# A change to a kernel

A Trainium2 kernel in Tile for eight cores. Each change is traced through the code before it is run; then its result is given, and at the end why.

## The inputs

From the reference program:

~~~python
kernel_name = 'mk_conv_preact_d2_conv_nhwc256_r2_d50e73'
~~~

The reference program's inputs, by name, type and shape, before any split over the cores:

~~~text
x: bfloat16 [32, 56, 56, 128]
L0_conv_qkv_weight: bfloat16 [384, 128]
L0_conv_qkv_bias: bfloat16 [384]
L0_conv_proj_weight: bfloat16 [128, 128]
L0_conv_proj_bias: bfloat16 [128]
L0_conv_rel_pos_table: bfloat16 [169, 8]
L1_conv_w: bfloat16 [3, 3, 128, 128]
L1_conv_pruning_mask: bfloat16 [1152, 128]
~~~

## The kernel

This version passes the check below.

~~~python
import ml_dtypes
import numpy as np
from concourse import bass, mybir
from concourse.libnrt import PhysicalAddress
from concourse.replica_groups import get_dma_mask_from_physical, logical_to_physical_core_id
BF = mybir.dt.bfloat16
F32 = mybir.dt.float32
ACTF = mybir.ActivationFunctionType
ALU = mybir.AluOpType
NI = 4
SC = 2.0 ** 20
LIM = (2.0 ** 66, 2.0 ** 14, 2.0 ** 12 * SC)
def input_shard_spec():
    return {"x": (("core_a", "core_b", "hbm"), None, None, None)}
def _consts():
    even = np.zeros((128, 2), np.float32)
    for p in range(128):
        even[p, (p // 16) % 2] = 1.0
    avg = np.zeros((128, 128), np.float32)
    for p in range(128):
        g = p // 4
        avg[p, 4 * g:4 * g + 4] = 0.25
    mask = np.zeros((128, 2, 4, 49), np.float32)
    lab = lambda i, last: (1 if i < 4 else 2) if last else 0
    for var in range(2):
        for pair in range(4):
            for w in range(2):
                wj = 2 * pair + w
                l = np.array([3 * lab(r, var == 1) + lab(c, wj == 7) for r in range(7) for c in range(7)])
                mask[64 * w:64 * w + 49, var, pair, :] = np.where(l[:, None] != l[None, :], -100.0, 0.0)
    ones = np.zeros((128, 2, 32), np.float32)
    ones[:, 0, :16] = 1.0 / SC
    ones[:, 1, 16:] = 1.0 / SC
    sel = np.zeros((85, 128), np.float32)
    for w in range(2):
        for m in range(49):
            sel[(6 - m // 7) * 13 + 6 - m % 7, 64 * w + m] = 1.0
    hm = np.zeros((128, 8), np.float32)
    for p in range(128):
        hm[p, p // 16] = 1.0
    even = np.concatenate([even, hm], 1)
    return even, avg, mask.reshape(128, -1), ones.reshape(128, -1), sel
def kernel(tc, ins, outs):
    nc = tc.nc
    out = outs[0]
    x = ins["x"]
    V, S, T, G, SP = nc.vector, nc.scalar, nc.tensor, nc.gpsimd, nc.sync
    even, avg_, mask_, ones_, sel_ = _consts()
    cb_d = nc.inline_tensor(np.concatenate([np.eye(128, dtype=np.float32), ones_, mask_], 1).astype(ml_dtypes.bfloat16), name="c_bf")
    cf_d = nc.inline_tensor(np.concatenate([avg_, even], 1).astype(np.float32), name="c_f")
    mn_d = nc.inline_tensor(np.stack([mask_.reshape(128, 2, 4, 49)[64 * w:64 * w + 49, v, p] for v in range(2) for w, p in ((0, 0), (1, 3))], 1).reshape(49, -1).astype(ml_dtypes.bfloat16), name="c_mn")
    land2 = [nc.dram_tensor(f"land2_{i}", (8, 7, 112, 512), BF) for i in range(NI)]
    sel_d = nc.inline_tensor(sel_.astype(ml_dtypes.bfloat16), name="c_sel")
    chunks = [(i, b0, b1) for i in range(2) for b0, b1 in ((0, 2), (2, 4), (4, 6), (6, 7))] + [(2, b, b + 1) for b in range(7)] + [(3, b, b + 1) for b in range(7)]
    land = [nc.dram_tensor(f"land{k}", (8, b1 - b0, 112, 512), BF) for k, (i, b0, b1) in enumerate(chunks) if i < 2 or (i == 2 and b0 < 3)]
    WORD = [7, 0, 1, 2, 3, 4, 5, 6]
    NB = 8 * NI
    from contextlib import ExitStack
    ctx = ExitStack()
    with ctx:
        cst = ctx.enter_context(tc.tile_pool(name="cst", bufs=1))
        wk = ctx.enter_context(tc.tile_pool(name="wk", bufs=2))
        sm = ctx.enter_context(tc.tile_pool(name="sm", bufs=4))
        ps_s = ctx.enter_context(tc.tile_pool(name="ps_s", bufs=1, space=bass.MemoryType.PSUM))
        ps_o = ctx.enter_context(tc.tile_pool(name="ps_o", bufs=1, space=bass.MemoryType.PSUM))
        ps_m = ctx.enter_context(tc.tile_pool(name="ps_m", bufs=2, space=bass.MemoryType.PSUM))
        sps = [ps_s.tile([128, 2, 512], F32, name=f"sp{h}") for h in range(2)]
        for t in sps:
            V.memset(t[:], 0.0)
        mm = lambda: ps_m.tile([128, 512], F32, name="mm")
        xT = [cst.tile([128, 3136], BF, name=f"xT{i}") for i in range(NI)]
        NXW = 4
        xw = [cst.tile([128, 8, 64], BF, name=f"xw{i}") for i in range(NXW)]
        x1 = xT
        xh = [cst.tile([128, 58, 60], BF, name=f"xh{i}") for i in range(2)]
        ob = [cst.tile([112, 7, 512], BF, name=f"ob{i}") for i in range(2)] * 2
        vE = [cst.tile([128, 4, 4, 32], BF, name=f"vE{i}") for i in range(3)]
        vO = [cst.tile([128, 4, 4, 32], BF, name=f"vO{i}") for i in range(3)]
        lsb = {k: cst.tile([112, 7, 512], BF, name=f"lsb{k}") for k, (i, b0, b1) in enumerate(chunks) if i == 3 or (i == 2 and b0 >= 3)}
        cb = cst.tile([128, 128 + 64 + 392], BF, name="cb")
        cf = cst.tile([128, 138], F32, name="cf")
        pT0 = cst.tile([128, 128], BF, name="pT0")
        wT = cst.tile([128, 384], BF, name="wT")
        pT = cst.tile([128, 128], BF, name="pT")
        tabr = cst.tile([85, 85, 8], BF, name="tabr")
        selb = cst.tile([85, 128], BF, name="selb")
        qkvb = cst.tile([128, 3], BF, name="qkvb")
        prb = cst.tile([128, 1], BF, name="prb")
        w_s = cst.tile([128, 9, 128], BF, name="w_s")
        m_s = cst.tile([128, 9, 128], BF, name="m_s")
        kw = cst.tile([128, 9, 128], BF, name="kw")
        epst = cst.tile([128, 1], F32, name="epst")
        tiny = cst.tile([128, 1], F32, name="tiny")
        accs = cst.tile([128, 98], F32, name="accs")
        mine = cst.tile([128, 16], F32, name="mine")
        every = cst.tile([128, 8, 16], F32, name="every")
        flag = cst.tile([1, 1], mybir.dt.int32, name="flag")
        brelN = cst.tile([49, 8, 49], BF, name="brelN")
        maskN = cst.tile([49, 4, 49], BF, name="maskN")
        onesf = cst.tile([128, 128], F32, name="onesf")
        for r0, r1 in ((0, 32), (32, 56)):
            SP.dma_start_transpose(out=xT[0][:, 56 * r0:56 * r1], in_=x[0, r0:r1].rearrange("r c h -> (r c) h"))
        S.dma_start(out=cf[:], in_=cf_d[:])
        S.dma_start(out=cb[:], in_=cb_d[:])
        S.dma_start(out=selb[:], in_=sel_d[:])
        tt = ins["L0_conv_rel_pos_table"][:, :]
        S.dma_start(out=tabr[:].rearrange("p k h -> p (k h)"), in_=bass.AP(tensor=tt.tensor, offset=tt.offset, ap=[[8, 85], [1, 680]]))
        S.preload_act_table_set("natural_log_exp_and_others")
        G.dma_start(out=qkvb[:], in_=ins["L0_conv_qkv_bias"].rearrange("(t p) -> p t", p=128))
        G.dma_start(out=prb[:], in_=ins["L0_conv_proj_bias"].rearrange("(p t) -> p t", t=1))
        SP.dma_start_transpose(out=wT[:], in_=ins["L0_conv_qkv_weight"][:, :])
        SP.dma_start_transpose(out=pT0[:], in_=ins["L0_conv_proj_weight"][:, :])
        for i in range(1, NI):
            SP.dma_start_transpose(out=xT[i][:, :], in_=x[i].rearrange("r c h -> (r c) h"))
        SP.dma_start(out=w_s[:], in_=ins["L1_conv_w"].rearrange("a b i o -> i (a b) o"))
        SP.dma_start(out=m_s[:], in_=ins["L1_conv_pruning_mask"].rearrange("(t i) o -> i t o", i=128))
        V.memset(epst[:], 1e-5)
        V.memset(tiny[:], 2.0 ** -58)
        V.memset(accs[:], 0.0)
        for t in xw:
            V.memset(t[:], 0.0)
        for t in vE + vO:
            V.memset(t[:], 0.0)
        ident = cb[:, 0:128]
        onesb = cb[:, 128:192].rearrange("p (a b) -> p a b", a=2)
        maskt = cb[:, 192:584].rearrange("p (a b c) -> p a b c", a=2, b=4)
        avg = cf[:, 0:128]
        evm = cf[:, 128:130]
        hmk = cf[:, 130:138]
        biasT = cst.tile([128, 2, 4, 4, 2, 49], BF, name="biasT")
        brel = cst.tile([128, 8, 49], BF, name="brel")
        def bias_setup():
            V.tensor_scalar(out=pT[:], in0=pT0[:], scalar1=1.0 / SC, scalar2=None, op0=ALU.mult)
            pbias = mm()
            T.matmul(pbias[:, :392].rearrange("p (h r c) -> p h r c", h=8, r=7), selb[:],
                     bass.AP(tensor=tabr[:].tensor, offset=tabr[:].offset, ap=[list(tabr[:].ap[0]), [1, 8], [104, 7], [8, 7]]), start=True, stop=True)
            S.copy(out=brel[:].rearrange("p h n -> p (h n)"), in_=pbias[:, :392])
        def bias_var(var):
            for par in range(2):
                G.tensor_tensor(out=biasT[:, var, :, :, par, :], in0=maskt[:, var].unsqueeze(1).to_broadcast([128, 4, 4, 49]),
                                in1=brel[:, par::2, :].unsqueeze(2).to_broadcast([128, 4, 4, 49]), op=ALU.add)
        def bias_exp(var):
            bv = biasT[:, var].rearrange("p a b c d -> p (a b c d)")
            S.activation(out=bv, in_=bv, func=ACTF.Exp, accum_out=accs[:, 64 + var:65 + var])
        sc9 = cst.tile([128, 128], F32, name="sc9")
        scb = cst.tile([128, 128], BF, name="scb")
        def conv_w1():
            G.memset(onesf[:], 1.0 / 1152.0)
            for t in xh:
                G.memset(t[:, 0, :], 0.0)
                G.memset(t[:, 57, :], 0.0)
                G.memset(t[:, 1:57, 0:2], 0.0)
                G.memset(t[:, 1:57, 58:60], 0.0)
            V.tensor_reduce(out=sc9[:], in_=w_s[:].rearrange("p t o -> p o t"), axis=mybir.AxisListType.X, op=ALU.add, apply_absolute_value=True)
            S.activation(out=kw[:], in_=w_s[:], func=ACTF.Sign)
        def conv_w2():
            pss = mm()
            T.matmul(pss[:, :128], onesf[:], sc9[:], start=True, stop=True)
            V.tensor_copy(out=scb[:], in_=pss[:, :128])
        def conv_w3():
            V.tensor_tensor(out=kw[:], in0=kw[:], in1=m_s[:], op=ALU.mult)
            V.tensor_tensor(out=kw[:], in0=kw[:], in1=scb[:].unsqueeze(1).to_broadcast([128, 9, 128]), op=ALU.mult)
        stt = {}
        def bn_piece(key, src, k):
            if key not in stt:
                stt[key] = sm.tile([128, 7, 6], F32, name="st" + key[0], tag="st" + key[0])
            V.bn_stats(out=stt[key][:, k, :], in_=src[:, 448 * k:448 * k + 448])
        def bn_fin(key):
            mv = sm.tile([128, 2], F32, name="mv")
            V.bn_aggr(out=mv[:], in_=stt[key][:])
            me = sm.tile([128, 2], F32, name="me")
            V.tensor_copy(out=me[:, 0:1], in_=mv[:, 0:1])
            V.scalar_tensor_tensor(out=me[:, 1:2], in0=mv[:, 0:1], scalar=mv[:, 0:1], in1=mv[:, 1:2], op0=ALU.mult, op1=ALU.add)
            return me
        def gstat(me):
            pg = mm()
            T.matmul(pg[:, 0:2], avg, me[:], start=True, stop=True)
            gm = sm.tile([128, 2], F32, name="gm")
            V.tensor_copy(out=gm[:], in_=pg[:, 0:2])
            nm2 = sm.tile([128, 1], F32, name="nm2")
            V.tensor_scalar(out=nm2[:], in0=gm[:, 0:1], scalar1=gm[:, 0:1], scalar2=-1.0, op0=ALU.mult, op1=ALU.mult)
            V.tensor_scalar(out=nm2[:], in0=nm2[:], scalar1=gm[:, 1:2], scalar2=0.0, op0=ALU.add, op1=ALU.max)
            rs = sm.tile([128, 1], F32, name="rs")
            S.activation(out=rs[:], in_=nm2[:], func=ACTF.Ln, bias=epst[:])
            S.activation(out=rs[:], in_=rs[:], func=ACTF.Exp, scale=-0.5)
            return gm, rs
        def hilo(src, name):
            t = sm.tile([128, 2], BF, name=name)
            V.tensor_copy(out=t[:, 0:1], in_=src)
            V.tensor_tensor(out=t[:, 1:2], in0=src, in1=t[:, 0:1], op=ALU.subtract)
            return t
        prm, wfs = {}, {}
        tmp = {}
        def prep_a(i):
            tmp[i] = bn_fin("a%d" % i)
        def prep_b(i):
            tmp[i] = gstat(tmp[i])
        def prep_b2(i):
            gm, rs = tmp[i]
            wf = cst.tile([128, 384], BF, name=f"wf{i % 2}", tag=f"wf{i % 2}")
            V.tensor_scalar(out=wf[:, 0:128], in0=wT[:, 0:128], scalar1=rs[:], scalar2=0.25, op0=ALU.mult, op1=ALU.mult)
            V.tensor_scalar(out=wf[:, 128:384], in0=wT[:, 128:384], scalar1=rs[:], scalar2=None, op0=ALU.mult)
            wfs[i] = wf
            tmp[i] = (wf, hilo(gm[:, 0:1], "mh"))
        def prep_c(i):
            wf, mh = tmp[i]
            pq = mm()
            T.matmul(pq[:, 0:2], wf[:, 0:128], mh[:], start=True, stop=True)
            T.matmul(pq[:, 2:4], wf[:, 256:384], mh[:], start=True, stop=True)
            pc = sm.tile([128, 4], F32, name="pc")
            V.tensor_copy(out=pc[:], in_=pq[:, 0:4])
            tmp[i] = (wf, pc)
        def prep_c2(i):
            wf, pc = tmp[i]
            qb = sm.tile([128, 1], F32, name="qb")
            V.scalar_tensor_tensor(out=qb[:], in0=qkvb[:, 0:1], scalar=0.25, in1=pc[:, 0:1], op0=ALU.mult, op1=ALU.subtract)
            V.tensor_tensor(out=qb[:], in0=qb[:], in1=pc[:, 1:2], op=ALU.subtract)
            pb = sm.tile([128, 1], F32, name="pb")
            prm[i] = (wf, qb, pb)
        def prep_c3(i):
            wf, pc = tmp[i]
            vb = sm.tile([128, 1], F32, name="vb")
            V.scalar_tensor_tensor(out=vb[:], in0=qkvb[:, 2:3], scalar=pc[:, 2:3], in1=pc[:, 3:4], op0=ALU.subtract, op1=ALU.subtract)
            tmp[i] = hilo(vb[:], "vh")
        def prep_d(i):
            pp = mm()
            T.matmul(pp[:, 0:2], pT[:], tmp[i][:], start=True, stop=True)
            pb = prm[i][2]
            V.tensor_reduce(out=pb[:], in_=pp[:, 0:2], axis=mybir.AxisListType.X, op=ALU.add)
            V.scalar_tensor_tensor(out=pb[:], in0=pb[:], scalar=SC, in1=prb[:], op0=ALU.mult, op1=ALU.add)
        qes, kts, ptd, ond, lts = {}, {}, {}, {}, {}
        def xwin(n):
            i, wi = n // 8, WORD[n % 8]
            d = xw[n % NXW][:, :, 0:49].rearrange("p w (r c) -> p w r c", r=7)
            s = xT[i][:].rearrange("p (r c) -> p r c", r=56)
            rows = [(0, 7, 7 * wi + 3)] if wi < 7 else [(0, 4, 52), (4, 7, 0)]
            for r0, r1, a in rows:
                sr = s[:, a:a + r1 - r0]
                G.tensor_copy(out=d[:, 0:7, r0:r1], in_=sr[:, :, 3:52].rearrange("p r (w c) -> p w r c", c=7))
                G.tensor_copy(out=d[:, 7, r0:r1, 0:4], in_=sr[:, :, 52:56])
                G.tensor_copy(out=d[:, 7, r0:r1, 4:7], in_=sr[:, :, 0:3])
        def stage_q(n):
            wf, qb, pb = prm[n // 8]
            pq = sps[0][:, 0, :]
            T.matmul(pq[:, :392].rearrange("p (w n) -> p w n", w=8), wf[:, 0:128], xw[n % NXW][:, :, 0:49], start=True, stop=True)
            qe = wk.tile([128, 2, 392], BF, name="qe")
            V.scalar_tensor_tensor(out=qe[:], in0=pq[:, :392].unsqueeze(1).to_broadcast([128, 2, 392]), scalar=qb[:],
                                   in1=evm.unsqueeze(2).to_broadcast([128, 2, 392]), op0=ALU.add, op1=ALU.mult)
            qes[n] = qe
        def stage_k(n):
            wf = wfs[n // 8]
            pk = sps[1][:, 0, :]
            T.matmul(pk[:, :392].rearrange("p (w n) -> p w n", w=8), wf[:, 128:256], xw[n % NXW][:, :, 0:49], start=True, stop=True)
            kt = wk.tile([128, 392], BF, name="kt")
            S.copy(out=kt[:], in_=pk[:, :392])
            kts[n] = kt
        def stage_v(n):
            wf = wfs[n // 8]
            pv = mm()
            for pr in range(4):
                T.matmul(pv[:, pr * 128:(pr + 1) * 128], xw[n % NXW][:, 2 * pr:2 * pr + 2, :].rearrange("p a s -> p (a s)"), wf[:, 256:384], start=True, stop=True)
            ve, vo = vE[n % 3], vO[n % 3]
            pvv = pv[:].rearrange("p (a q d) -> p a q d", q=2, d=16)
            cp = S.copy
            cp(out=ve[:].rearrange("p a h e -> p (a h) e")[:, :, 0:16], in_=pvv[:, :, 0, :])
            cp(out=vo[:].rearrange("p a h e -> p (a h) e")[:, :, 16:32], in_=pvv[:, :, 1, :])
        def stage_s(n):
            qe, kt = qes[n], kts[n]
            for pr in range(4):
                for hp in range(4):
                    for w in range(2):
                        wn = 2 * pr + w
                        T.matmul(sps[hp // 2][64 * w:64 * w + 49, hp % 2, pr * 98:(pr + 1) * 98].rearrange("p (a n) -> p a n", a=2), kt[32 * hp:32 * hp + 32, wn * 49:wn * 49 + 49],
                                 qe[32 * hp:32 * hp + 32, :, wn * 49:wn * 49 + 49], start=True, stop=True, skip_group_check=True)
        def stage_x(n, half):
            sp = sps[half]
            pe = wk.tile([128, 2, 4, 2, 49], BF, name="pe", bufs=3)
            S.activation(out=pe[:113].rearrange("p h a b c -> p h (a b c)"), in_=sp[:113, :, :392], func=ACTF.Exp, accum_out=accs[:113, 2 * n + half:2 * n + half + 1])
            ptd[n, half] = pe
        def mult(n, half, pr=(0, 4), eng=None):
            var = 1 if WORD[n % 8] == 7 else 0
            if pr[0] == 0:
                ptd[n, half] = ptd[n, half], wk.tile([128, 2, 4, 2, 49], BF, name="pt", bufs=5)
            pe, pt = ptd[n, half]
            f = (lambda t: t.rearrange("p h a b c -> p (h a b c)")) if pr == (0, 4) else (lambda t: t[:, :, pr[0]:pr[1]].rearrange("p h a b c -> p h (a b c)"))
            if eng is None:
                eng = V if n == NB - 1 or (half and n not in cv and (n % 2 == 0 or n > 9)) else G
            eng.tensor_tensor(out=f(pt[:113]), in0=f(pe[:113]), in1=f(biasT[:113, var, 2 * half:2 * half + 2]), op=ALU.mult)
            if pr[1] == 4:
                ptd[n, half] = pt
        def stage_o(n, od=None):
            ve, vo = vE[n % 3], vO[n % 3]
            od = ps_o.tile([128, 2, 512], F32, name="od") if od is None else od
            for par in range(2):
                for hp in range(4):
                    for w in range(2):
                        T.matmul(od[32 * hp:32 * hp + 32, w, 256:452].rearrange("p (a n) -> p a n", a=4), onesb[64 * w:64 * w + 49, par, :],
                                 ptd[n, hp // 2][64 * w:64 * w + 49, hp % 2, :, par, :], start=(par == 0), stop=(par == 1), skip_group_check=True)
            for pr in range(4):
                for par in range(2):
                    for hp in range(4):
                        for w in range(2):
                            T.matmul(od[32 * hp:32 * hp + 32, w, pr * 49:pr * 49 + 49], (ve, vo)[par][64 * w:64 * w + 49, pr, hp, :],
                                     ptd[n, hp // 2][64 * w:64 * w + 49, hp % 2, pr, par, :], start=(par == 0), stop=(par == 1), skip_group_check=True)
            lts[n] = od
        def stage_ln(n):
            od = lts[n]
            lt = wk.tile([128, 2, 196], F32, name="lt")
            S.activation(out=lt[:], in_=od[:, :, 256:452], func=ACTF.Ln, bias=tiny[:])
            lts[n] = (lt, od)
        def stage_e(n):
            if type(lts[n]) is not tuple:
                stage_ln(n)
            lt, od = lts[n]
            S.activation(out=lt[:], in_=lt[:], func=ACTF.Exp, scale=-1.0, accum_out=accs[:, 66 + n:67 + n])
        def stage_n(n):
            lt, od = lts.pop(n)
            on = wk.tile([128, 8, 49], BF, name="on")
            V.tensor_tensor(out=on[:].rearrange("p (a w) n -> p w a n", w=2), in0=od[:, :, 0:196].rearrange("p w (a n) -> p w a n", a=4),
                            in1=lt[:].rearrange("p w (a n) -> p w a n", a=4), op=ALU.mult)
            ond[n] = on
        pjs = {}
        def stage_p(n, add=True):
            pj = mm()
            pv = pj[:, :392].rearrange("p (r c) -> p r c", r=7)
            ov = ond[n][:].rearrange("p w (r c) -> p w r c", r=7)
            T.matmul(pv[:, :, 3:52].rearrange("p r (w c) -> p r w c", c=7), pT[:], ov[:, 0:7].rearrange("p w r c -> p r w c"), start=True, stop=True)
            T.matmul(pv[:, :, 52:56], pT[:], ov[:, 7, :, 0:4], start=True, stop=True)
            T.matmul(pv[:, :, 0:3], pT[:], ov[:, 7, :, 4:7], start=True, stop=True)
            pjs[n] = pj
            if add:
                x1_add(n)
        def x1_add(n):
            i, wi = n // 8, WORD[n % 8]
            pb, pj = prm[i][2], pjs.pop(n)
            for r0, r1, d in [(0, 7, 7 * wi + 3)] if wi < 7 else [(0, 4, 52), (4, 7, 0)]:
                sl = slice(56 * d, 56 * (d + r1 - r0))
                V.scalar_tensor_tensor(out=x1[i][:, sl], in0=pj[:, 56 * r0:56 * r1], scalar=pb[:], in1=xT[i][:, sl], op0=ALU.add, op1=ALU.add)
        def stage_bn(n):
            i, wi = n // 8, WORD[n % 8]
            if n % 8 == 0:
                stt["b%d" % i] = sm.tile([128, 9, 6], F32, name="stb", tag="stb")
            for k, r0, r1 in [(wi, 7 * wi + 3, 7 * wi + 10)] if wi < 7 else [(7, 52, 56), (8, 0, 3)]:
                V.bn_stats(out=stt["b%d" % i][:, k, :], in_=x1[i][:, 56 * r0:56 * r1])
        def gn2_a(i):
            tmp["g", i] = bn_fin("b%d" % i)
        def gn2_b(i):
            tmp["g", i] = gstat(tmp["g", i])
        def gn2_c(i, parts=((0, 18), (18, 56))):
            gm, rs = tmp["g", i]
            nb = sm.tile([128, 1], F32, name="nb")
            V.tensor_scalar(out=nb[:], in0=gm[:, 0:1], scalar1=rs[:], scalar2=-1.0, op0=ALU.mult, op1=ALU.mult)
            for r0, r1 in parts:
                V.tensor_scalar(out=xh[xsel[i]][:, 1 + r0:1 + r1, 2:58], in0=x1[i][:, 56 * r0:56 * r1].rearrange("p (r c) -> p r c", c=56), scalar1=rs[:], scalar2=nb[:], op0=ALU.mult, op1=ALU.add)
        ys, pcs, xsel = {}, {}, [0, 1, 0, 1]
        def conv1(i, b, t0=0, t1=9, bank=None):
            if t0 == 0:
                pcs[i, b] = mm() if bank is None else bank
            pc = pcs[i, b]
            h = xh[xsel[i]]
            for t in range(t0, t1):
                T.matmul(pc[:, :448].rearrange("p (r c) -> p r c", r=8), kw[:, t, :], h[:, 8 * b + t // 3:8 * b + t // 3 + 8, 1 + t % 3:57 + t % 3], start=(t == 0), stop=(t == 8))
        def conv_add(i, b):
            pc = pcs.pop((i, b))
            y = wk.tile([128, 448], BF, name="y")
            V.tensor_tensor(out=y[:], in0=pc[:, :448], in1=x1[i][:, 448 * b:448 * b + 448], op=ALU.add)
            ys[i, b] = y
        def conv2(i, b, spare=False):
            if spare:
                pt_ = sps[1][:112, 1, 0:256].bitcast(BF).rearrange("p (j c) -> p j c", j=4)
            else:
                pt_ = ps_m.tile([112, 4, 128], BF, name="mmt", tag="mm")[:]
            for j in range(4):
                T.transpose(out=pt_[:, j, :], in_=ys[i, b][:, j:j + 445:4], identity=ident)
            (V.tensor_copy if spare else S.copy)(out=ob[i][:, b, :], in_=pt_.rearrange("p j c -> p (j c)"))
        cbox = []
        def send(k):
            i, b0, b1 = chunks[k] if k < len(chunks) else (k - len(chunks) - 1, 0, 7)
            land_k = None if k in lsb else land[k] if k < len(chunks) else land2[i]
            src = ob[i][:, b0:b1, :]
            ov = lambda img: out[img, 8 * b0:8 * b1].rearrange("r c f -> (r c f)").rearrange("(b p f) -> p b f", p=112, f=512)
            for arm in tc.SwitchCoreId([mybir.EngineType.Pool, mybir.EngineType.SP], n=128):
                rank = arm.logical % 8
                base = arm.logical - rank
                dphys = logical_to_physical_core_id(base)
                dphys = getattr(dphys, "phys", dphys)
                if rank == 0:
                    cbox[0].wait_entry_barrier(synchronizes=[lsb[k][:] if k in lsb else land_k[:]])
                    SP.dma_start(out=ov(i), in_=src)
                    inc = 0
                    for r in range(1, 8):
                        sp_ = logical_to_physical_core_id(base + r)
                        sp_ = getattr(sp_, "phys", sp_)
                        inc += bin(get_dma_mask_from_physical(sp_, dphys)).count("1")
                    cbox[0].wait_inc(cbox[0].sems[k], inc, acquire=[lsb[k][:] if k in lsb else land_k[:]])
                    dst = out[:, 8 * b0:8 * b1].rearrange("(k i) r c f -> i k (r c f)", i=NI)[i, 1:8]
                    if k not in lsb:
                        SP.dma_start(out=dst, in_=land_k[1:8].rearrange("k b p f -> k (b p f)"))
                    else:
                        SP.dma_start(out=dst.rearrange("k (p f) -> p k f", f=512), in_=lsb[k][:])
                else:
                    pa = PhysicalAddress.from_phys(dphys, node_id=arm.node_id_4)
                    cbox[0].remote_dma(land_k[rank].rearrange("b p f -> p b f") if k not in lsb else lsb[k][:, rank - 1, :], src if k not in lsb else ob[i][:, b0, :], remote_sem=cbox[0].sems[k], pid=pa.pnc, routing_id=pa.rid,
                                  dma_engine_mask=get_dma_mask_from_physical(int(arm) % 128, dphys))
        ck = {(i, b1): k for k, (i, b0, b1) in enumerate(chunks)}
        def flag_send():
            okt = sm.tile([128, 98], F32, name="okt")
            for a, b, lim in ((0, 64, LIM[0]), (64, 66, LIM[1]), (66, 98, LIM[2])):
                V.tensor_scalar(out=okt[:, a:b], in0=accs[:, a:b], scalar1=lim, scalar2=None, op0=ALU.is_le)
            okm = sm.tile([128, 1], F32, name="okm")
            V.tensor_reduce(out=okm[:], in_=okt[:], axis=mybir.AxisListType.X, op=ALU.min)
            V.tensor_copy(out=mine[:], in_=okm[:].to_broadcast([128, 16]))
            cc = cbox[0]
            cc.remote_dma_broadcast_einops(every[:], mine[:], remote_sem=cc.sems[len(chunks)], repeat="R p f -> S p R f")
            cc.wait_inc(cc.sems[len(chunks)], 16, acquire=[every[:]])
        def flag_min():
            tmp["f"] = sm.tile([128, 1], F32, name="okm")
            V.tensor_reduce(out=tmp["f"][:], in_=every[:], axis=mybir.AxisListType.XY, op=ALU.min)
        def flag_mm():
            okm, pf = tmp["f"], mm()
            T.matmul(pf[0:1, 0:1], okm[:], onesf[:, 0:1], start=True, stop=True)
            tmp["f"] = pf
        def flag_out():
            V.tensor_scalar(out=flag[:], in0=tmp["f"][0:1, 0:1], scalar1=-1152.0, scalar2=128.0, op0=ALU.mult, op1=ALU.add)
        def slow_image(i):
            xtok = lsb[max(lsb)][:].rearrange("p a f -> p (a f)").rearrange("p (t c) -> p t c", c=128)
            SP.dma_start(out=xtok, in_=x[i].rearrange("r c h -> (r c) h").rearrange("(t p) h -> p t h", p=112))
            for t4 in range(7):
                pt_ = ps_m.tile([128, 4, 128], BF, name="mmx", tag="mm")
                for j in range(4):
                    T.transpose(out=pt_[:, j, 0:112], in_=xtok[:, 4 * t4 + j, :], identity=ident[:112, :112])
                V.tensor_copy(out=xT[i][:, 448 * t4:448 * t4 + 448].rearrange("p (j t) -> p j t", j=4), in_=pt_[:, :, 0:112])
            stt.pop("a%d" % i)
            stt.pop("b%d" % i)
            for k in range(7):
                bn_piece("a%d" % i, xT[i], k)
            for f in (prep_a, prep_b, prep_b2, prep_c, prep_c2, prep_c3, prep_d):
                f(i)
            wf, qb, pb = prm[i]
            qm = xh[1][:].rearrange("p r c -> p (r c)")[:, 0:3136].rearrange("p (h n) -> p h n", h=8)
            vm = w_s[:49, 0:8, :]
            wa = w_s[:49]
            vd = bass.AP(tensor=wa.tensor, offset=wa.offset, ap=[list(wa.ap[0]), [144, 8], [1, 16]])
            for n in range(8 * i, 8 * i + 8):
                wi = WORD[n % 8]
                xwin(n)
                pq = sps[0][:, 0, :]
                T.matmul(pq[:, :392].rearrange("p (w n) -> p w n", w=8), wf[:, 0:128], xw[n % NXW][:, :, 0:49], start=True, stop=True)
                for h in range(8):
                    V.tensor_scalar(out=qm[:, h, :], in0=pq[:, :392], scalar1=qb[:], scalar2=hmk[:, h:h + 1], op0=ALU.add, op1=ALU.mult)
                stage_k(n)
                kt = kts[n]
                on = wk.tile([128, 8, 49], BF, name="on")
                for w in range(8):
                    sp = sps[0][:49, 1, 0:392].rearrange("p (h m) -> p h m", h=8)
                    for h in range(8):
                        T.matmul(sp[:, h], qm[:, h, 49 * w:49 * w + 49], kt[:, 49 * w:49 * w + 49], start=True, stop=True)
                    sf_ = wk.tile([128, 2, 196], F32, name="lt")
                    sf = sf_[:49].rearrange("p a b -> p (a b)").rearrange("p (h m) -> p h m", h=8)
                    V.tensor_tensor(out=sf, in0=sp, in1=brelN[:], op=ALU.add)
                    V.tensor_tensor(out=sf, in0=sf, in1=maskN[:, 2 * (wi == 7) + (w == 7), :].unsqueeze(1).to_broadcast([49, 8, 49]), op=ALU.add)
                    mx = sm.tile([49, 8], F32, name="mx")
                    V.tensor_reduce(out=mx[:], in_=sf, axis=mybir.AxisListType.X, op=ALU.max)
                    V.tensor_tensor(out=sf, in0=sf, in1=mx[:].unsqueeze(2).to_broadcast([49, 8, 49]), op=ALU.subtract)
                    S.activation(out=sf, in_=sf, func=ACTF.Exp)
                    dn = sm.tile([49, 8], F32, name="dn")
                    V.tensor_reduce(out=dn[:], in_=sf, axis=mybir.AxisListType.X, op=ALU.add)
                    V.reciprocal(out=dn[:], in_=dn[:])
                    V.tensor_scalar(out=dn[:], in0=dn[:], scalar1=SC, scalar2=None, op0=ALU.mult)
                    p_ = wk.tile([128, 2, 4, 2, 49], BF, name="pe", bufs=3)
                    p = p_[:49, 0].rearrange("p a b c -> p (a b) c")
                    V.tensor_tensor(out=p, in0=sf, in1=dn[:].unsqueeze(2).to_broadcast([49, 8, 49]), op=ALU.mult)
                    px = ps_m.tile([128, 4, 128], BF, name="mmx", tag="mm")
                    pxv = px[:49].rearrange("p a b -> p (a b)")[:, 0:400].rearrange("p (h n) -> p h n", h=8)[:, :, 0:49]
                    for h in range(8):
                        T.transpose(out=pxv[:, h], in_=p[:, h], identity=ident[:49, :49])
                    q_ = wk.tile([128, 2, 4, 2, 49], BF, name="pt", bufs=5)
                    pq_ = q_[:49, 0].rearrange("p a b c -> p (a b) c")
                    V.tensor_copy(out=pq_, in_=pxv)
                    pv = sps[1][:49, 0, 0:128]
                    T.matmul(pv, xw[n % NXW][:, w, 0:49], wf[:, 256:384], start=True, stop=True)
                    V.tensor_copy(out=vd, in_=pv.rearrange("p (h d) -> p h d", h=8))
                    po = sps[1][:, 1, 0:49]
                    for h in range(8):
                        T.matmul(po, vm[:, h, :], pq_[:, h], start=(h == 0), stop=(h == 7))
                    V.tensor_copy(out=on[:, w, :], in_=po)
                ond[n] = on
                stage_p(n)
            for k in range(7):
                bn_piece("b%d" % i, x1[i], k)
            gn2_a(i)
            gn2_b(i)
            gn2_c(i)
            for b in range(7):
                conv1(i, b)
                conv_add(i, b)
                conv2(i, b)
            send(len(chunks) + 1 + i)
        def slow():
            for i in range(NI):
                xsel[i] = 0
            SP.dma_start(out=maskN[:].rearrange("p a b -> p (a b)"), in_=mn_d[:])
            px = ps_m.tile([128, 4, 128], BF, name="mmx", tag="mm")
            pxv = px[:49].rearrange("p a b -> p (a b)")[:, 0:400].rearrange("p (h n) -> p h n", h=8)[:, :, 0:49]
            for h in range(8):
                T.transpose(out=pxv[:, h], in_=brel[:49, h, :], identity=ident[:49, :49])
            V.tensor_copy(out=brelN[:], in_=pxv)
            V.memset(w_s[:], 0.0)
            for i in range(NI):
                slow_image(i)
        early, late = {}, {}
        first = {1: [0, 0, 1, 1, 2, 3, 4], 2: list(range(6, 13)), 3: list(range(13, 20))}
        for i in range(1, NI):
            b = 8 * (i - 1)
            for k in range(7):
                late.setdefault(first[i][k], []).append(lambda i=i, k=k: bn_piece("a%d" % i, xT[i][:], k))
            late.setdefault(b + 4, []).append(lambda i=i: prep_a(i))
            early.setdefault(b + 5, []).append(lambda i=i: prep_b(i))
            late.setdefault(b + 5, []).append(lambda i=i: prep_b2(i))
            early.setdefault(b + 6, []).append(lambda i=i: prep_c(i))
            late.setdefault(b + 6, []).extend([lambda i=i: prep_c2(i), lambda i=i: prep_c3(i)])
            early.setdefault(b + 7, []).append(lambda i=i: prep_d(i))
        late.setdefault(5, []).append(conv_w1)
        late.setdefault(6, []).append(conv_w2)
        late.setdefault(7, []).append(conv_w3)
        cv = {8 * i + 10 + b: (i, b) for i in range(NI - 1) for b in range(7)}
        for n in (31, 32):
            cv.pop(n)
        E = mybir.EngineType
        with tc.manual_schedule(engines={E.PE, E.Activation, E.DVE, E.Pool}):
            for k in range(7):
                bn_piece("a0", xT[0], k)
            prep_a(0)
            xwin(0)
            bias_setup()
            bias_var(1)
            bias_var(0)
            xwin(1)
            prep_b(0)
            prep_b2(0)
            bias_exp(1)
            stage_k(0)
            prep_c(0)
            prep_c2(0)
            stage_q(0)
            stage_v(0)
            prep_c3(0)
            prep_d(0)
        late.setdefault(0, []).append(lambda: bias_exp(0))
        pend = []
        tq = []
        E = mybir.EngineType
        def flush(spare=False):
            if tq:
                c = tq.pop(0)
                conv2(*c, spare)
                if (c[0], c[1] + 1) in ck:
                    pend.append(ck[c[0], c[1] + 1])
        def bn(n):
            stage_bn(n)
            if n % 8 == 7:
                gn2_a(n // 8)
        with tc.manual_schedule(engines={E.PE, E.Activation, E.DVE, E.Pool}):
            for n in range(NB - 1):
                if n == 2:
                    cbox.append(ctx.enter_context(tc.collective(replica_groups=[list(range(8))], shared_outs=[l[:] for l in land] + [l[:] for l in lsb.values()] + [l[:] for l in land2] + [every[:]], sems=len(chunks) + 1 + NI)))
                if n + 2 < NB:
                    xwin(n + 2)
                stage_s(n)
                if n % 8 == 1 and n > 8:
                    stage_p(n - 2)
                    stage_bn(n - 2)
                    stage_x(n, 0)
                    mult(n, 0)
                    stage_x(n, 1)
                    stage_o(n - 1)
                    mult(n, 1)
                    while pend:
                        send(pend.pop(0))
                    gn2_a(n // 8 - 1)
                    stage_q(n + 1)
                    stage_ln(n - 1)
                    stage_k(n + 1)
                    stage_e(n - 1)
                    gn2_b(n // 8 - 1)
                    stage_n(n - 1)
                    flush()
                    stage_v(n + 1)
                    gn2_c(n // 8 - 1)
                    for f in late.get(n, []):
                        f()
                    continue
                stage_x(n, 0)
                mult(n, 0)
                stage_x(n, 1)
                if n >= 1:
                    stage_o(n - 1)
                if n >= 2:
                    stage_p(n - 2)
                mult(n, 1, (0, 3) if n in cv else (0, 4))
                while pend:
                    send(pend.pop(0))
                if n >= 2 and n in cv and n % 8 != 1:
                    bn(n - 2)
                for f in early.get(n, []):
                    f()
                if n in cv:
                    conv1(*cv[n], 0, 4)
                if n + 1 < NB:
                    stage_q(n + 1)
                    if n in cv:
                        mult(n, 1, (3, 4), V)
                    if n >= 1:
                        stage_ln(n - 1)
                    stage_k(n + 1)
                if n >= 1:
                    stage_e(n - 1)
                if n in cv and n + 1 < NB:
                    stage_v(n + 1)
                if n in cv:
                    conv1(*cv[n], 4, 6)
                    flush(True)
                    conv1(*cv[n], 6, 9)
                if n not in cv:
                    flush(True)
                if n >= 1:
                    stage_n(n - 1)
                if n >= 2 and n not in cv and n % 8 != 1:
                    bn(n - 2)
                if n in cv:
                    conv_add(*cv[n])
                if n + 1 < NB and n not in cv:
                    stage_v(n + 1)
                flush(True)
                if n in cv:
                    tq.append(cv[n])
                for f in late.get(n, []):
                    f()
            n = NB - 1
            stage_s(n)
            stage_x(n, 0)
            mult(n, 0)
            stage_x(n, 1)
            stage_o(n - 1)
            stage_e(n - 1)
            stage_p(n - 2, False)
            conv2(*tq.pop(0))
            pend.append(ck[2, 5])
            conv1(2, 5, 0, 6, bank=sps[0][:, 0, :])
            mult(n, 1)
            x1_add(n - 2)
            bn(n - 2)
            while pend:
                send(pend.pop(0))
            stage_o(n, sps[1])
            stage_n(n - 1)
            stage_e(n)
            stage_p(n - 1)
            conv1(2, 5, 6, 9)
            od = ps_o.tile([128, 2, 512], F32, name="od")
            stage_n(n)
            bn(n - 1)
            stage_p(n)
            bn(n)
            conv1(2, 6, 0, 6, bank=od[:, 0, :])
            conv_add(2, 5)
            gn2_b(NI - 1)
            conv1(2, 6, 6, 9)
            conv2(2, 5)
            send(ck[2, 6])
            gn2_c(NI - 1, ((0, 9), (9, 25), (25, 56)))
            conv_add(2, 6)
            tq.append((2, 6))
            banks = [sps[1][:, 0, :], sps[0][:, 0, :], od[:, 0, :]]
            for b in range(7):
                if b == 1:
                    flag_send()
                conv1(NI - 1, b, bank=banks[b % 3])
                flush()
                if b == 4:
                    flag_mm()
                conv_add(NI - 1, b)
                if b == 3:
                    flag_min()
                if b == 4:
                    flag_out()
                tq.append((NI - 1, b))
                while pend:
                    send(pend.pop(0))
            flush()
            send(pend.pop(0))
        bad = nc.values_load(flag[0:1, 0:1], min_val=0, max_val=128)
        with tc.If(bad > 0):
            slow()
~~~

## The check

Each version is built for the chip and then run in the instruction-level simulator with its race detector on. The run must end, and the outputs must be finite and agree with the reference within bounds. A version can fail by a data race, a semaphore race, a deadlock, NaN or inf, wrong values, a read of memory that it has not written, or a refusal by the build. The simulator fills memory that was never written with NaN and refuses most reads of bytes that still belong to an earlier tile. Tile gives a tile its slot at its first write; tiles of one tag take their slots in the order in which the code first writes them, while other ready work may be reordered; a deadlock over slots is found when the kernel is built.

## Change 1, to the kernel above

~~~diff
--- before.py
+++ after.py
@@ -91,7 +91,7 @@
         kw = cst.tile([128, 9, 128], BF, name="kw")
         epst = cst.tile([128, 1], F32, name="epst")
         tiny = cst.tile([128, 1], F32, name="tiny")
-        accs = cst.tile([128, 98], F32, name="accs")
+        accs = cst.tile([128, 99], F32, name="accs")
         mine = cst.tile([128, 16], F32, name="mine")
         every = cst.tile([128, 8, 16], F32, name="every")
         flag = cst.tile([1, 1], mybir.dt.int32, name="flag")
@@ -139,9 +139,11 @@
             for par in range(2):
                 G.tensor_tensor(out=biasT[:, var, :, :, par, :], in0=maskt[:, var].unsqueeze(1).to_broadcast([128, 4, 4, 49]),
                                 in1=brel[:, par::2, :].unsqueeze(2).to_broadcast([128, 4, 4, 49]), op=ALU.add)
-        def bias_exp(var):
-            bv = biasT[:, var].rearrange("p a b c d -> p (a b c d)")
-            S.activation(out=bv, in_=bv, func=ACTF.Exp, accum_out=accs[:, 64 + var:65 + var])
+        def bias_exp(var, half=None):
+            bv = biasT[:, var] if half is None else biasT[:, var, 2 * half:2 * half + 2]
+            bv = bv.rearrange("p a b c d -> p (a b c d)")
+            k = 98 if half else 64 + var
+            S.activation(out=bv, in_=bv, func=ACTF.Exp, accum_out=accs[:, k:k + 1])
         sc9 = cst.tile([128, 128], F32, name="sc9")
         scb = cst.tile([128, 128], BF, name="scb")
         def conv_w1():
@@ -284,7 +286,7 @@
             pe, pt = ptd[n, half]
             f = (lambda t: t.rearrange("p h a b c -> p (h a b c)")) if pr == (0, 4) else (lambda t: t[:, :, pr[0]:pr[1]].rearrange("p h a b c -> p h (a b c)"))
             if eng is None:
-                eng = V if n == NB - 1 or (half and n not in cv and (n % 2 == 0 or n > 9)) else G
+                eng = V if n == NB - 1 or (half and n not in cv) else G
             eng.tensor_tensor(out=f(pt[:113]), in0=f(pe[:113]), in1=f(biasT[:113, var, 2 * half:2 * half + 2]), op=ALU.mult)
             if pr[1] == 4:
                 ptd[n, half] = pt
@@ -404,8 +406,8 @@
                                   dma_engine_mask=get_dma_mask_from_physical(int(arm) % 128, dphys))
         ck = {(i, b1): k for k, (i, b0, b1) in enumerate(chunks)}
         def flag_send():
-            okt = sm.tile([128, 98], F32, name="okt")
-            for a, b, lim in ((0, 64, LIM[0]), (64, 66, LIM[1]), (66, 98, LIM[2])):
+            okt = sm.tile([128, 99], F32, name="okt")
+            for a, b, lim in ((0, 64, LIM[0]), (64, 66, LIM[1]), (66, 98, LIM[2]), (98, 99, LIM[1])):
                 V.tensor_scalar(out=okt[:, a:b], in0=accs[:, a:b], scalar1=lim, scalar2=None, op0=ALU.is_le)
             okm = sm.tile([128, 1], F32, name="okm")
             V.tensor_reduce(out=okm[:], in_=okt[:], axis=mybir.AxisListType.X, op=ALU.min)
@@ -544,9 +546,6 @@
             prep_c2(0)
             stage_q(0)
             stage_v(0)
-            prep_c3(0)
-            prep_d(0)
-        late.setdefault(0, []).append(lambda: bias_exp(0))
         pend = []
         tq = []
         E = mybir.EngineType
@@ -593,6 +592,33 @@
                 stage_x(n, 0)
                 mult(n, 0)
                 stage_x(n, 1)
+                if n not in cv:
+                    if n >= 1:
+                        stage_o(n - 1)
+                    if n == 0:
+                        prep_c3(0)
+                        prep_d(0)
+                        bias_exp(0, 0)
+                    if n == 1:
+                        bias_exp(0, 1)
+                    stage_q(n + 1)
+                    mult(n, 1)
+                    if n >= 1:
+                        stage_ln(n - 1)
+                    stage_k(n + 1)
+                    if n >= 2:
+                        stage_p(n - 2)
+                    for f in early.get(n, []):
+                        f()
+                    if n >= 1:
+                        stage_e(n - 1)
+                        stage_n(n - 1)
+                    if n >= 2:
+                        bn(n - 2)
+                    stage_v(n + 1)
+                    for f in late.get(n, []):
+                        f()
+                    continue
                 if n >= 1:
                     stage_o(n - 1)
                 if n >= 2:
~~~

### Trace

1. The diff, in order.
- `accs` grows from 98 to 99 F32 columns, 4 bytes per partition.
- `bias_exp` takes `half`; it exponentiates all of `biasT[:, var]` or two of its four head groups, and sums into column 64, 65 or 98.
- `mult` picks the DVE for half 1 on every `n not in cv`, so odd n up to 9 move from Pool to DVE.
- `okt` becomes 99 columns, with a fourth limit group (98, 99).
- `prep_c3(0)`, `prep_d(0)` and the late `bias_exp(0)` leave the prologue and the n = 0 tail.
- A new branch for `n not in cv` reorders the stages of a trip and ends in `continue`. It touches `sps[0]`, `sps[1]`, `od`, and tags mm, pe, pt, qe, kt, lt, on.

2. Which trips take the new branch? `cv` holds 10..16, 18..24 and 26..30. The rest below 31 are 0..9, 17 and 25. Trips 9, 17 and 25 satisfy `n % 8 == 1 and n > 8` and continue earlier. The branch therefore runs for n = 0..8. `n + 1 < NB` always holds there, so its unguarded calls are in range.

3. What do the skipped calls cost? The old path ran `send` from `pend`, and `flush(True)`. `tq` first receives an entry at n = 10 and, inside the loop, `pend` fills only from `flush`. Both lists are empty through n = 8, so nothing is lost and no send moves.

4. Columns of `accs`. `k = 98 if half else 64 + var` gives 65 for `bias_exp(1)`, 64 for `bias_exp(0, 0)` and 98 for `bias_exp(0, 1)`. `stage_e` uses 66 + n, at most 97, so column 98 is free. `V.memset(accs[:], 0.0)` covers all 99. In `flag_send` the four ranges 0:64, 64:66, 66:98, 98:99 write every column of `okt` before `tensor_reduce` reads it. Each half sum covers 784 of the 1568 positive values, so the limit 2^14 is looser than before. The flag stays 0 where it was 0.

5. Shape of the half view: `biasT[:, var, 2 * half:2 * half + 2]` is [128, 2, 4, 2, 49], and `"p a b c d -> p (a b c d)"` has five axes for it. The two groups are contiguous, 784 elements. ScalarE reads and writes SBUF in bf16 with an F32 accumulator, as in the unsplit call.

6. Is each half exponentiated before use? At n = 0, `WORD[0]` is 7, so var is 1, done by `bias_exp(1)` in the prologue. At n = 1, var is 0. `mult(1, 0)` reads groups 0:2, exponentiated by `bias_exp(0, 0)` in trip 0. `mult(1, 1)` reads groups 2:4; in trip 1 `bias_exp(0, 1)` stands before `stage_q(n + 1)` and `mult(n, 1)`. `mult(1, 0)` comes before `bias_exp(0, 1)` but touches the other half. The next var 1 trip is n = 8, long after. Tile's recorded read-after-write dependence orders ACT ahead of Pool and DVE. No raw bias reaches a product.

7. The moved preps. `prep_c3(0)` needs `tmp[0] = (wf, pc)` from `prep_c(0)`; no code between overwrites `tmp[0]`. `prep_d(0)` needs `pT` from `bias_setup` and `prm[0]` from `prep_c2(0)`. It makes the first write of pb(0). The first reader of pb(0) outside `prep_d(0)` is `x1_add(0)`, reached from `stage_p(0)` in trip 2. `stage_q` uses only wf and qb, and `stage_v` only wf. Tag pb has four slots and pb(1) is written in trip 7, so order 0, 1 is kept.

8. Slots of mm, two banks, trip 0: pv(0) is released by the two `S.copy` calls in the prologue. pp of `prep_d(0)` is released by the DVE `tensor_reduce`. pv(1) follows. Trip 5: pj(3) is read by `x1_add` at once, pg of `prep_b(1)` is copied at once, then pv(6). Each reader is traced before the next tile's write, so no engine sits in front of its own release.

9. Other slots, middle trip n = 4. od has one slot: `stage_o(3)` needs `stage_n(2)`, traced in trip 3. pt has five: pt(3,0), pt(3,1), pt(4,0) are live, then `stage_o(3)` precedes the write of pt(4,1). pe has three, each freed by its `mult`. qe(5) takes the slot of qe(3), read by `stage_s(3)`; kt likewise. on(3) is written after `stage_p(2)` read on(2); two slots hold both. lt(3) follows lt(2), last read in trip 3. `vE[5 % 3]` was last read by `stage_o(2)` in trip 3. Could the manual order form a ring? Every wait points to an earlier traced instruction, so it cannot.

10. PSUM banks. `stage_q(n + 1)` writes `sps[0][:, 0, :]` after `stage_x(n, 0)`, and `stage_k(n + 1)` writes `sps[1][:, 0, :]` after `stage_x(n, 1)`. Both reads are traced earlier, and Tile makes the write wait. On the od banks ACT reads 256:452 in `stage_ln` and DVE reads 0:196 in `stage_n`; `stage_n` consumes lt from `stage_e`, which follows `stage_ln`, so the reads do not overlap. `stage_o` finishes its sums before the per-`pr` groups, and no other group is open in od. `stage_q` now follows it but writes another bank.

11. The move of odd half-1 products to DVE: operands are `pe[:113]`, `biasT[:113]` and `pt[:113]`, all SBUF, all starting at partition 0. The skill's hang rule needs two SBUF inputs in different start quadrants, which is absent. In trip 9, `stage_x(9, 1)` still precedes `mult(9, 1)`.

12. Early and late work. `stage_q(8)` in trip 7 needs `prm[1]`, set by `prep_c2(1)` in the late work of trip 6, and wf from trip 5. pb(1) is written by `prep_d(1)` in trip 7, before `x1_add(8)` at n = 10. `stage_v(n + 1)` now precedes nothing that needs it before trip n + 1's `stage_o` successor.

13. Handover at n = 8 to 9: trip 8 makes q, k, v of 9, `stage_n(7)` and `bn(6)`. Trip 9 runs `stage_p(7)`, `stage_bn(7)`, `stage_o(8)` and `gn2_a(0)`. All eight window rows of image 0 enter the statistics once, as the nine rows of stb require.

14. Weighing. No step left a fault open. The riskiest new access is `mult(1, 1)` reading groups 2:4 of var 0, closed by `bias_exp(0, 1)` standing before it in the same trip. The second is pb(0), closed by `stage_p(n - 2)` starting only at n = 2. Growth in SBUF, before padding, is about 20 bytes per partition. The forecast is that the version passes.

Verdict before the run: it passes the check (chance of passing: 93 in 100).

### Result

The version passed the check.

## Why change 1 passed

A near version produced NaN or inf:

~~~text
concourse.bass_interp.WorkerFailure: Worker process crashed during simulation: 1 (exit code 1), 2 (exit code 1), 3 (exit code 1), 4 (exit code 1), 5 (exit code 1), 6 (exit code 1), 7 (exit code 1), 8 (exit code 1)
Worker 1 raised bass_rust.NonfiniteError: dt.float32@od_531_set+256:[[1024, 128], [512, 2], [1, 196]]_acted has 13168 nan elements, 26.243622448979593%
(The other workers' errors are in this exception's `raised`, and on stderr.)
~~~

From that version to this one:

~~~diff
--- before.py
+++ after.py
@@ -600,4 +600,6 @@
                         prep_d(0)
                         bias_exp(0, 0)
+                    if n == 1:
+                        bias_exp(0, 1)
                     stage_q(n + 1)
                     mult(n, 1)
@@ -605,6 +607,4 @@
                         stage_ln(n - 1)
                     stage_k(n + 1)
-                    if n == 1:
-                        bias_exp(0, 1)
                     if n >= 2:
                         stage_p(n - 2)
~~~

The easiest place to break is `mult(1, 1)`. It reads groups 2:4 of `biasT` for var 0, and those bytes hold the plain sum of mask and bias from `bias_var(0)` until `bias_exp(0, 1)` exponentiates them in place. Now the line stands before `stage_q(n + 1)` and `mult(n, 1)` in trip 1, so Tile orders the ACT write before the DVE read. The unchanged kernel was protected by the late `bias_exp(0)` of trip 0.

In the near version `bias_exp(0, 1)` came after `stage_k(n + 1)`, behind that `mult`. Tile keeps the traced order of these two conflicting accesses, so `mult(1, 1)` multiplied by the raw bias: initialised memory, no race, wrong operand. Raw values can be negative, and masked entries hold about -100, so the sums that `stage_o(1)` forms in `od[:, :, 256:452]` can be negative, and `ACTF.Ln` in `stage_ln` gives NaN. The message names od at +256 with 2 by 196 values on 128 partitions: the operand of that Ln, likely `stage_ln(1)` in trip 2. Its 13168 of 50176 values fit inside the 25088 on partitions 64 to 127, where half 1 (hp 2 and 3) lands. The deciding rule, that Tile preserves the traced order of conflicting accesses to the same bytes of one tile, comes from the language; the operands come from the code.

On a chip. No chip run of this version is shown, and a pass in the simulator leaves that open.

The trace in hindsight. The forecast was right. Step 6 decided it: it placed `bias_exp(0, 1)` before `mult(n, 1)` in trip 1 and checked that `mult(1, 0)` touches only the other half. Step 14 named the same read as the riskiest, and the near version failed exactly there. Recounted: the branch runs for n = 0 to 8, each half holds 784 values, and `accs` plus `okt` grow by 4 + 16 = 20 bytes before padding. The pass also settles the slot orders of steps 8 and 9 for the build. No step rested on left-out lines.

To carry over. When an in-place transform of a shared table is split and moved later, check for each part that it is traced before the first reader of that part. Tile orders conflicting accesses as written, so a late transform gives raw operands instead of a race.
